# A change to a kernel

A Trainium2 kernel in raw Bass. Each change is traced through the code before it is run; then its result is given, and at the end why.

## The inputs

From the reference program:

~~~python
kernel_name = 'mk_adaln_ffn_d1_seqx_r8_2f0212'
~~~

The reference program's inputs, by name, type and shape:

~~~text
x: float32 [128, 32, 512]
itok_B_78_3631: int32 [128]
L0_cond_log_dt: float32 [32]
L0_cond_C: float32 [32, 64, 2]
L0_cond_log_A_real: float32 [32, 64]
L0_cond_A_imag: float32 [32, 64]
L0_cond_D: float32 [32]
L0_ffn_gate_w: float32 [1376, 512]
L0_ffn_up_w: float32 [1376, 512]
L0_ffn_down_w: float32 [512, 1376]
L0_ffn_gate_w_scale: float32 []
L0_ffn_up_w_scale: float32 []
L0_ffn_down_w_scale: float32 []
L0_ffn_gate_in_scale: float32 []
L0_ffn_up_in_scale: float32 []
L0_ffn_down_in_scale: float32 []
~~~

## The kernel

This version passes the check below. Lines that stand in the diff are not repeated here, as marked.

~~~python
from contextlib import ExitStack
import math
import numpy as np
# ... lines 4 to 9 stand in the diff
ACT = mybir.ActivationFunctionType
P = 128
B, C, L = 128, 32, 512
N = 64
I = 1376
HB = 4
NBLK = C // HB
TOK = HB * B
LB = L // P
# ... lines 19 to 25 stand in the diff
READ = 1
EMPTY = 2
UP20 = 2.0 ** 20
FLOOR = 1.5 * 2.0 ** 14
MAGIC = 1.5 * 2.0 ** 23
LOG2E = 1.4426950408889634
LN2_HI = 0.693145751953125
# ... lines 33 to 46 stand in the diff
        def sem(name):
            return ctx.enter_context(nc.semaphore(name))
        def bank(name):
            return ctx.enter_context(nc.psum_tensor(name, [P, 512], F32))
        gate_ps = [bank(f"gate_ps{i}") for i in range(2)]
        up_ps = [bank(f"up_ps{i}") for i in range(2)]
        down_ps = [bank(f"down_ps{i}") for i in range(2)]
        y_ps = [bank(f"y_ps{i}") for i in range(2)]
        wg = sb("wg", [P, LB, I], BF16)
# ... lines 56 to 62 stand in the diff
        lenf = sb("lenf", [P, B])
        mask = sb("mask", [P, LB, B])
# ... lines 65 to 109 stand in the diff
            if not (isinstance(v, int) and v <= 0):
                eng.wait_ge(s, v)
        block = ctx.enter_context(nc.Block())
        @block.sync
        def _(sp):
            sp.dma_start(prm[:], params).then_inc(params_in, 16)
            sp.dma_start(cst[:], consts).then_inc(consts_in, 16)
            sp.dma_start(scl[:], scales.partition_broadcast(P)).then_inc(scales_in, 16)
            sp.dma_start(leni[:], length.partition_broadcast(P)).then_inc(scales_in, 16)
# ... lines 119 to 144 stand in the diff
                load_x_t(g, par)
                load_toep(g, par)
            def turn(g, par, conv):
                at_least(sp, out_done, EMPTY + HB * (g - 1))
                store(g - 2, par)
                load_res(g, par)
                if conv:
                    next_conv(g + 2, par)
            next_conv(2, 0)
            next_conv(3, 1)
            with sp.Fori(0, (NBLK - 4) // 2) as j:
                turn(2 * j + 2, 0, True)
                turn(2 * j + 3, 1, True)
            turn(NBLK - 2, 0, False)
            turn(NBLK - 1, 1, False)
            sp.wait_ge(out_done, EMPTY + HB * (NBLK - 1))
            store(NBLK - 2, 0)
            for t in range(HB):
                sp.wait_ge(out_done, EMPTY + HB * (NBLK - 1) + t + 1)
                sp.dma_start(out[:, HB * (NBLK - 1) + t, :], osb[1][:, t, :]).then_inc(stored[1], 16)
            sp.wait_ge(stored[0], 16 * (NBLK // 2 + 1))
            sp.wait_ge(stored[1], 16 * (NBLK // 2 + HB))
        @block.gpsimd
        def _(pool):
            nc.gpsimd.memset(zrow[:], 0.0).then_inc(zeros_set, 1)
            pool.dma_start(wg[:], wg_d).then_inc(weights_in, 16)
            pool.dma_start(wu[:], wu_d).then_inc(weights_in, 16)
# ... lines 172 to 213 stand in the diff
                nc.scalar.activation(yc[q][:, 1, :], ym[q][:], ACT.Abs,
                                     scale=fac[:, R_UP20:R_UP20 + 1]).then_inc(yscaled, 1)
            def abs_prod(n, par, c):
                b = (par + c) % 2
                w = width(c)
# ... lines 219 to 225 stand in the diff
                    w = width(c)
                    if c:
                        abs_prod(n - 1, par, c - 1)
                    elif not first:
                        abs_prod(n - 1, 1 - par, CH - 1)
                    at_least(act, gate_ready, n + 1)
                    at_least(act, prod_done, n - 1)
                    nc.scalar.activation(sil[b][0:w, :], gate_ps[b][0:w, :], ACT.Silu,
# ... lines 234 to 266 stand in the diff
                for s in range(HB * c, HB * (c + 1)):
                    t, k = divmod(s, CH)
                    w = width(k)
                    if t == 0:
                        at_least(pe, hq_ready, CH * g + k + 1)
                    if k == 0:
                        at_least(pe, out_done, EMPTY + HB * g + t - 1)
                    mm = nc.tensor.matmul(down_ps[t % 2][:], hq[par][0:w, k, t * P:(t + 1) * P],
                                          wd[0:w, k, :], start=(k == 0), stop=(k == CH - 1))
                    if k == CH - 1:
                        mm.then_inc(down_ready, 1)
            def slots(g, par, half, down, ahead):
                for c in range(CH):
                    n = CH * g + c
                    b = (par + c) % 2
# ... lines 282 to 287 stand in the diff
                                              yq[par][:, 0, k, :], start=(k == 0), stop=(k == LB - 1))
                    mm.then_inc(gate_ready, 1)
                    at_least(pe, prod_done, n - 1)
                    for k in range(LB):
                        mm = nc.tensor.matmul(up_ps[b][0:w, :], wu[:, k, c * P:c * P + w],
                                              yq[par][:, 1, k, :], start=(k == 0), stop=(k == LB - 1))
                    mm.then_inc(up_ready, 1)
                    for step, h, distances in CONV_PLAN.get(c, ()):
                        if step <= ahead:
                            conv(g + step, (par + step) % 2, half + (1 if step == 2 else par), h, distances)
                    if down:
                        down_part(g - 1, 1 - par, c)
            for h in range(HB):
                conv(0, 0, 0, h, [0, 1, 3, 2])
            conv(1, 1, 0, 0, [0, 1, 3, 2])
            conv(1, 1, 0, 1, [0])
            pe.wait_ge(weights_in, 64)
            slots(0, 0, 0, False, 2)
            with pe.Fori(0, (NBLK - 4) // 2) as j:
                slots(2 * j + 1, 1, j, True, 2)
                slots(2 * j + 2, 0, j + 1, True, 2)
            slots(NBLK - 3, 1, (NBLK - 3) // 2, True, 2)
            slots(NBLK - 2, 0, (NBLK - 2) // 2, True, 1)
            slots(NBLK - 1, 1, None, True, 0)
            for c in range(CH):
                down_part(NBLK - 1, 1, c)
        @block.vector
        def _(dve):
            v = nc.vector
            done = [0]
            def link(ins):
                done[0] += 1
                ins.then_inc(chain, 1)
# ... lines 321 to 376 stand in the diff
            v.tensor_tensor(s(30), cr, s(27), ALU.mult)
            link(v.tensor_tensor(s(31), ci, s(26), ALU.mult))
            link(v.tensor_tensor(s(28), s(28), s(29), ALU.subtract))
            link(v.tensor_tensor(s(30), s(30), s(31), ALU.add))
            ai = pr[:, 2:3, :]
            v.tensor_tensor(s(32), s(9), s(9), ALU.mult)
            link(v.tensor_tensor(s(33), ai, ai, ALU.mult))
            link(v.tensor_tensor(s(32), s(32), s(33), ALU.add))
            link(v.reciprocal(s(32), s(32)))
            v.tensor_tensor(s(34), s(30), ai, ALU.mult)
            v.tensor_tensor(s(35), s(28), s(9), ALU.mult)
            v.tensor_tensor(s(36), s(30), s(9), ALU.mult)
            link(v.tensor_tensor(s(37), s(28), ai, ALU.mult))
            link(v.tensor_tensor(s(34), s(34), s(35), ALU.subtract))
            link(v.tensor_tensor(s(36), s(36), s(37), ALU.add))
            link(v.tensor_tensor(s(34), s(34), s(32), ALU.mult))
            link(v.tensor_tensor(s(36), s(36), s(32), ALU.mult))
            v.tensor_scalar(sm[0:N, 38, :], sm[0:N, 34, :], 2.0, None, ALU.mult)
            v.tensor_scalar(sm[0:N, 39, :], sm[0:N, 36, :], 2.0, None, ALU.mult)
# ... lines 396 to 428 stand in the diff
                at_least(dve, y_ready, m + 1)
                at_least(dve, yscaled, m - 1)
                v.tensor_tensor(ym[q][:], y_ps[q][:], mask[:].rearrange("p k b -> p (k b)"),
                                ALU.mult).then_inc(ym_done, 1)
            def magic_y(g, h):
                m = HB * g + h
                q = h % 2
# ... lines 436 to 452 stand in the diff
                    at_least(dve, xres_in[par], 16 * (half + 1))
                    at_least(dve, stored[par], 16 * (half + 1))
                at_least(dve, down_ready, READ + HB * g + t + 1)
                v.scalar_tensor_tensor(osb[par][:, t, :], down_ps[t % 2][:], f(S_DOWN), xres[par][:, t, :],
                                       ALU.mult, ALU.add).then_inc(out_done, 1)
            def slots(g, par, prev_half, first, ahead):
                for c in range(CH):
                    n = CH * g + c
                    b, w = (par + c) % 2, width(c)
                    before = (n - 1, par, g, c - 1) if c else (n - 1, 1 - par, g - 1, CH - 1)
                    lag = c > 0 or not first
                    if lag:
                        rounded_sum(before[0], before[1], before[3])
                    at_least(dve, silu_done, n + 1)
                    at_least(dve, up_ready, n + 1)
                    v.scalar_tensor_tensor(hv[b][0:w, :], up_ps[b][0:w, :], fac[0:w, S_UP:S_UP + 1], sil[b][0:w, :],
                                           ALU.mult, ALU.mult).then_inc(prod_done, 1)
                    if lag:
                        rounded(*before)
                    at_least(dve, prod_done, n + 1)
                    v.tensor_scalar(hv[b][0:w, :], hv[b][0:w, :], FP8_MAX, -FP8_MAX,
                                    ALU.min, ALU.max).then_inc(clip_done, 1)
                    if c in MASK_PLAN and MASK_PLAN[c][0] <= ahead:
                        mask_y(g + MASK_PLAN[c][0], MASK_PLAN[c][1])
                    if ahead and c in MAGIC_PLAN:
# ... lines 478 to 488 stand in the diff
                slots(2 * j + 1, 1, j, False, 2)
                slots(2 * j + 2, 0, j, False, 2)
            slots(NBLK - 3, 1, NBLK // 2 - 2, False, 2)
            slots(NBLK - 2, 0, NBLK // 2 - 2, False, 1)
            slots(NBLK - 1, 1, NBLK // 2 - 1, False, 0)
            last_n = CH * NBLK - 1
            rounded_sum(last_n, 1, CH - 1)
            rounded(last_n, 1, NBLK - 1, CH - 1)
            for t in range(HB):
                residual(NBLK - 1, 1, NBLK // 2 - 1, t)
CONV_PLAN = {
    8: [(2, 0, [0])], 9: [(2, 0, [1, 3])], 10: [(2, 0, [2]), (2, 1, [0])],
    0: [(1, 1, [1, 3])], 1: [(1, 1, [2])],
    2: [(1, 2, [0])], 3: [(1, 2, [1, 3])], 4: [(1, 2, [2]), (1, 3, [0])],
    5: [(1, 3, [1, 3])], 6: [(1, 3, [2])],
# ... lines 504 to 519 stand in the diff
    from concourse.bass_utils import run_bass_kernel_spmd
    a = {k: np.asarray(v) for k, v in inputs.items()}
    x = a["x"]
    xt = x.transpose(1, 2, 0).reshape(NBLK, HB, LB, P, B)[:, :, :, ::-1, :]
    xt = xt.transpose(0, 3, 1, 2, 4).reshape(NBLK, P, HB, L)
    def both(z):
        return np.concatenate([z.T, z.T], axis=0)
    params = np.concatenate([
        np.broadcast_to(a["L0_cond_log_dt"][None, :], (P, C)), both(a["L0_cond_log_A_real"]),
        both(a["L0_cond_A_imag"]), both(a["L0_cond_C"][..., 0]), both(a["L0_cond_C"][..., 1])], axis=1)
    scales = np.stack([a[f"L0_ffn_{n}"].reshape(()) for n in
                       ("gate_in_scale", "up_in_scale", "down_in_scale", "gate_w_scale", "up_w_scale", "down_w_scale")])
    def by_k(w):
        return w.T.reshape(LB, P, I).transpose(1, 0, 2)
    arrays = {
        "in_xT": xt, "in_x": x, "in_length": a["itok_B_78_3631"], "in_params": params, "in_consts": trig_constants(),
        "in_D": a["L0_cond_D"].reshape(1, C), "in_scales": scales,
        "in_gate": by_k(a["L0_ffn_gate_w"]), "in_up": by_k(a["L0_ffn_up_w"]), "in_down": a["L0_ffn_down_w"].T,
    }
    nc = bacc.Bacc("TRN2", target_bir_lowering=False, num_devices=1)
    arrays = {k: np.ascontiguousarray(z) for k, z in arrays.items()}
    args = [nc.dram_tensor(k, z.shape, mybir.dt.from_np(z.dtype), kind="ExternalInput").ap() for k, z in arrays.items()]
    args.append(nc.dram_tensor("out", (B, C, L), F32, kind="ExternalOutput").ap())
    adaln_ffn_kernel(nc, *args)
    r = run_bass_kernel_spmd(nc, [arrays], core_ids=[0])
    return r.results[0]["out"]
~~~

## The check

Each version is built for the chip and then run in the instruction-level simulator with its race detector on. The run must end, and the outputs must be finite and agree with the reference within bounds. A version can fail by a data race, a semaphore race, a deadlock, NaN or inf, wrong values, a read of memory that it has not written, or a refusal by the build. The simulator fills memory that was never written with NaN and refuses most reads of bytes that still belong to an earlier tile. The race detector takes semaphore waits and drains, with what follows from them, as order. Queue order serves between TensorE's matmuls and transposes, except in the row-tile case below; on another engine it does not order a compute instruction's write after an earlier compute instruction's read, whatever the distance. It also counts as data races, when nothing orders them, two engines on one PSUM bank and 32-partition quadrant, reads included; two matmuls from different row tiles of one tiling mode into one bank and quadrant; and two Pool instructions in which different Q7 cores both read or both write the same 16 partitions, the cores being counted from each operand's start partition. A wait on an engine's compute instruction covers its earlier compute instructions. Most reads of SBUF or PSUM bytes last written under another tensor's name are refused, padding included.

## Change 1, to the kernel above

~~~diff
--- before.py
+++ after.py
@@ -4,6 +4,7 @@
 import concourse.bass as bass
 from concourse import mybir
 F32 = mybir.dt.float32
+F32R = mybir.dt.float32r
 BF16 = mybir.dt.bfloat16
 I32 = mybir.dt.int32
 ALU = mybir.AluOpType
@@ -19,7 +20,7 @@
 CH = -(-I // P)
 TAIL = I - (CH - 1) * P
 KA, KB = 16, 32
-M = KB + 2 * KA
+M = KB + KA
 PADK = P - 1
 ROW = 640
 FP8_MAX = 448.0
@@ -33,14 +34,13 @@
 LN2_LO = 0.6931471805599453 - LN2_HI
 INV_2PI = 1.0 / (2 * math.pi)
 PI2_1 = 6.28125
-PI2_2 = round((2 * math.pi - PI2_1) * 2 ** 20) / 2 ** 20
-PI2_3 = 2 * math.pi - PI2_1 - PI2_2
+PI2_2 = 2 * math.pi - PI2_1
 PI_IN = 3.1415925
 def width(c):
     return P if c < CH - 1 else TAIL
 def adaln_ffn_kernel(nc, xT, xn, length, params, consts, dskip, scales, wg_d, wu_d, wd_d, out):
-    kpad = nc.dram_tensor("kpad_scratch", (C, ROW), F32, kind="Internal")
-    toep_d = bass.AP(kpad, 0, [[HB * ROW, NBLK], [1, P], [ROW, HB], [1, L]])
+    kpad = nc.dram_tensor("kpad_scratch", (2, C, ROW), F32R, kind="Internal")
+    toep_d = [bass.AP(kpad, i * C * ROW, [[HB * ROW, NBLK], [1, P], [ROW, HB], [1, L]]) for i in range(2)]
     with ExitStack() as ctx:
         def sb(name, shape, dt=F32):
             return ctx.enter_context(nc.sbuf_tensor(name, shape, dt))
@@ -56,7 +56,7 @@
         wu = sb("wu", [P, LB, I], BF16)
         wd = sb("wd", [P, CH, L], BF16)
         prm = sb("prm", [P, 5 * C])
-        cst = sb("cst", [P, 2 * M + LB])
+        cst = sb("cst", [P, M + 5 + LB])
         scl = sb("scl", [P, 6])
         dsk = sb("dsk", [1, C])
         leni = sb("leni", [P, B], I32)
@@ -65,45 +65,55 @@
         fac = sb("fac", [P, 10])
         R_GATE, R_UP, S_GATE, S_UP, S_DOWN, R_DOWN, T_UP, R_GATE20, R_UP20 = range(9)
         sm = sb("sm", [P, 40, C])
-        dec = sb("dec", [P, C, KB + KA])
-        e2 = sb("e2", [P, C, KB])
-        g1 = sb("g1", [P, C, KA])
-        g2 = sb("g2", [P, C, KA])
-        krow = sb("krow", [KA, C, KB])
-        zrow = sb("zrow", [C, P])
-        toep = [sb(f"toep{i}", [P, HB, L]) for i in range(2)]
+        zrow = sb("zrow", [C, P], F32R)
+        toep = [sb(f"toep{i}", [P, 2, HB, L], F32R) for i in range(2)]
+        xhi = [sb(f"xhi{i}", [P, L], F32R) for i in range(2)]
+        xlo = [sb(f"xlo{i}", [P, L], F32R) for i in range(2)]
         xt = [sb(f"xt{i}", [P, HB, L]) for i in range(2)]
         xres = [sb(f"xres{i}", [P, HB, L]) for i in range(2)]
         osb = [sb(f"osb{i}", [P, HB, L]) for i in range(2)]
         ym = [sb(f"ym{i}", [P, L]) for i in range(2)]
         yv = [sb(f"yv{i}", [P, 2, L]) for i in range(2)]
         yc = [sb(f"yc{i}", [P, 2, L]) for i in range(2)]
-        yt = [sb(f"yt{i}", [P, 2, L]) for i in range(2)]
+        yt = sb("yt", [P, 2, L])
         yq = [sb(f"yq{i}", [P, 2, LB, TOK], BF16) for i in range(2)]
         sil = [sb(f"sil{i}", [P, TOK]) for i in range(2)]
         hv = [sb(f"hv{i}", [P, TOK]) for i in range(2)]
         hc = [sb(f"hc{i}", [P, TOK]) for i in range(2)]
-        ht = [sb(f"ht{i}", [P, TOK]) for i in range(2)]
+        ht = sb("ht", [P, TOK])
         hq = [sb(f"hq{i}", [P, CH, TOK], BF16) for i in range(2)]
-        ang = osb[0][:].rearrange("p h l -> p (h l)").rearrange("p (c m) -> p c m", m=M)
-        turns = osb[1][:].rearrange("p h l -> p (h l)").rearrange("p (c m) -> p c m", m=M)
-        sinv = hq[1][:].rearrange("p k n -> p (k n)").bitcast(F32)[:, 0:C * M].rearrange("p (c m) -> p c m", m=M)
+        def inside(tile, lo, n, dt=F32):
+            flat = tile[:].rearrange("p a b -> p (a b)")
+            flat = flat if flat.dtype == dt else flat.bitcast(dt)
+            return flat[:, C * lo:C * (lo + n)].rearrange("p (c m) -> p c m", m=n)
+        ang, g1 = inside(osb[0], 0, M), inside(osb[0], M, KA)
+        turns, g2 = inside(osb[1], 0, M), inside(osb[1], M, KA)
+        dec, e2 = inside(hq[0], 0, M), inside(hq[0], M, KB)
+        esin, gcos, gsin = inside(hq[1], 0, KB), inside(hq[1], KB, KA), inside(hq[1], KB + KA, KA)
+        krow = [inside(xres[1], i * KB, KB, F32R)[0:KA] for i in range(2)]
         params_in, consts_in, scales_in = sem("params_in"), sem("consts_in"), sem("scales_in")
         weights_in = sem("weights_in")
+        xt_in = [sem(f"xt_in{i}") for i in range(2)]
         conv_in = [sem(f"conv_in{i}") for i in range(2)]
         xres_in = [sem(f"xres_in{i}") for i in range(2)]
         chain = sem("chain")
-        zeros_set, k_stored = sem("zeros_set"), sem("k_stored")
+        zeros_set, k_stored = sem("zeros_set"), [sem(f"k_stored{i}") for i in range(2)]
+        toep_first = [sem(f"toep_first{h}") for h in range(HB)]
+        parts_ready, decay_ready, gabs_ready = sem("parts_ready"), sem("decay_ready"), sem("gabs_ready")
         small_ang_ready, small_sin_ready = sem("small_ang_ready"), sem("small_sin_ready")
         ang_ready, sin_ready = sem("ang_ready"), sem("sin_ready")
         dec_arg_ready, dec_ready = sem("dec_arg_ready"), sem("dec_ready")
-        factors_ready, k_ready, kroabs_ready, kprod_ready = (
-            sem("factors_ready"), sem("k_ready"), sem("kroabs_ready"), sem("kprod_ready"))
+        pool_chain = sem("pool_chain")
+        e2_ready, g_ready, scales_ready = sem("e2_ready"), sem("g_ready"), sem("scales_ready")
+        k_ready, skip_added, khi_ready, klo_ready = (
+            sem("k_ready"), sem("skip_added"), sem("khi_ready"), sem("klo_ready"))
         gate_ready, up_ready, silu_done = sem("gate_ready"), sem("up_ready"), sem("silu_done")
         prod_done, clip_done, abs_ready = sem("prod_done"), sem("clip_done"), sem("abs_ready")
         t_done, hq_ready = sem("t_done"), sem("hq_ready")
         y_ready, ym_done, yscaled = sem("y_ready"), sem("ym_done"), sem("yscaled")
         ymagic_done, yt_done, yq_ready = sem("ymagic_done"), sem("yt_done"), sem("yq_ready")
+        yq_first = sem("yq_first")
+        xhi_ready, xlo_ready = sem("xhi_ready"), sem("xlo_ready")
         down_ready, out_done = sem("down_ready"), sem("out_done")
         stored = [sem(f"stored{i}") for i in range(2)]
         def at_least(eng, s, v):
@@ -119,26 +129,33 @@
             sp.dma_start(dsk[:], dskip).then_inc(scales_in, 16)
             sp.wait_ge(zeros_set, 1)
             for i in range(2):
-                rows = slice(i * C // 2, (i + 1) * C // 2)
-                sp.dma_start(kpad.ap()[rows, 0:PADK], zrow[rows, 0:PADK]).then_inc(stored[i], 16)
+                sp.dma_start(bass.AP(kpad, i * C * ROW, [[ROW, C], [1, PADK]]), zrow[:, 0:PADK]).then_inc(stored[i], 16)
             def load_x_t(g, par):
-                sp.dma_start(xt[par][:], xT[g]).then_inc(conv_in[par], 16)
+                sp.dma_start(xt[par][:], xT[g]).then_inc(xt_in[par], 16)
             def load_toep(g, par):
-                sp.dma_start(toep[par][:], toep_d[g]).then_inc(conv_in[par], 16)
+                for i in range(2):
+                    sp.dma_start(toep[par][:, i], toep_d[i][g]).then_inc(conv_in[par], 16)
             def load_res(g, par):
                 sp.dma_start(xres[par][:], xn[:, bass.ts(g, HB), :]).then_inc(xres_in[par], 16)
             def store(g, par):
                 sp.dma_start(out[:, bass.ts(g, HB), :], osb[par][:]).then_inc(stored[par], 16)
             load_x_t(0, 0)
             load_x_t(1, 1)
-            sp.wait_ge(kroabs_ready, 2)
-            sp.dma_start(bass.AP(kpad, PADK, [[KB, KA], [ROW, C], [1, KB]]), krow[:]).then_inc(k_stored, 16)
             sp.wait_ge(stored[0], 16)
             sp.wait_ge(stored[1], 16)
-            sp.wait_ge(k_stored, 16)
-            load_toep(0, 0)
+            half = C // 2
+            for b in range(2):
+                for i in range(2):
+                    sp.wait_ge((khi_ready, klo_ready)[i], b + 1)
+                    sp.dma_start(bass.AP(kpad, (i * C + b * half) * ROW + PADK, [[KB, KA], [ROW, half], [1, KB]]),
+                                 krow[i][:, b * half:(b + 1) * half, :]).then_inc(k_stored[b], 16)
+            sp.wait_ge(k_stored[0], 32)
+            for h in range(HB):
+                for i in range(2):
+                    sp.dma_start(toep[0][:, i, h], toep_d[i][0, :, h]).then_inc(toep_first[h], 16)
             load_toep(1, 1)
             load_res(0, 0)
+            sp.wait_ge(k_stored[1], 32)
             load_res(1, 1)
             def next_conv(g, par):
                 at_least(sp, y_ready, HB * (g - 1))
@@ -172,42 +189,112 @@
             pool.dma_start(wd[:, 0:CH - 1, :],
                            wd_d[0:(CH - 1) * P, :].rearrange("(k p) n -> p k n", p=P)).then_inc(weights_in, 16)
             pool.dma_start(wd[0:TAIL, CH - 1, :], wd_d[(CH - 1) * P:I, :]).then_inc(weights_in, 16)
-            def round_y(g, par, h):
+            count = [0]
+            def link(ins):
+                count[0] += 1
+                ins.then_inc(pool_chain, 1)
+                pool.wait_ge(pool_chain, count[0])
+            gp = nc.gpsimd
+            pool.wait_ge(consts_in, 16)
+            pool.wait_ge(decay_ready, 1)
+            gp.tensor_tensor(dec, sm[:, 14:15, :].rearrange("p o h -> p h o").broadcast_to([P, C, M]),
+                             cst[:, 0:M].rearrange("p (o m) -> p o m", o=1).broadcast_to([P, C, M]),
+                             ALU.mult).then_inc(dec_arg_ready, 1)
+            def s(i):
+                return sm[:, i, :]
+            link(gp.tensor_scalar(s(19), s(14), -87.0, None, ALU.max))
+            link(gp.tensor_scalar(s(20), s(19), LOG2E, MAGIC, ALU.mult, ALU.add))
+            link(gp.tensor_scalar(s(20), s(20), MAGIC, None, ALU.subtract))
+            for ln2 in (LN2_HI, LN2_LO):
+                link(gp.tensor_scalar(s(21), s(20), ln2, None, ALU.mult))
+                link(gp.tensor_tensor(s(19), s(19), s(21), ALU.subtract))
+            link(gp.tensor_scalar(s(22), s(19), 1.0 / math.factorial(7), None, ALU.mult))
+            for d in range(6, 0, -1):
+                link(gp.tensor_scalar(s(22), s(22), 1.0 / math.factorial(d), None, ALU.add))
+                link(gp.tensor_tensor(s(22), s(22), s(19), ALU.mult))
+            link(gp.tensor_scalar(s(23).bitcast(I32), s(20), 127.0, 2.0 ** 23, ALU.add, ALU.mult))
+            link(gp.tensor_tensor(s(22), s(22), s(23), ALU.mult))
+            link(gp.tensor_scalar(s(23), s(23), -1.0, None, ALU.add))
+            link(gp.tensor_tensor(s(24), s(22), s(23), ALU.add))
+            gp.tensor_scalar(s(25), s(24), 1.0, None, ALU.add).then_inc(parts_ready, 1)
+            pool.wait_ge(dec_ready, 1)
+            pool.wait_ge(sin_ready, 1)
+            gp.tensor_tensor(e2, esin, dec[:, :, 0:KB], ALU.mult).then_inc(e2_ready, 1)
+            def split_x(g, par, h):
+                m = HB * g + h
+                at_least(pool, xhi_ready, m + 1)
+                nc.gpsimd.tensor_tensor(xlo[h % 2][:], xt[par][:, h, :], xhi[h % 2][:].bitcast(F32),
+                                        ALU.subtract).then_inc(xlo_ready, 1)
+            def round_y(g, par, h, versions=2):
                 m = HB * g + h
                 q = h % 2
+                n = versions
                 at_least(pool, ymagic_done, m + 1)
-                nc.gpsimd.tensor_tensor(yt[q][:], yv[q][:], yc[q][:], ALU.add).then_inc(yt_done, 1)
+                nc.gpsimd.tensor_tensor(yt[:, 0:n], yv[q][:, 0:n], yc[q][:, 0:n], ALU.add).then_inc(yt_done, 1)
                 at_least(pool, yt_done, m + 1)
                 at_least(pool, up_ready, CH * (g - 1))
                 nc.gpsimd.tensor_tensor(
-                    yq[par][:, :, :, h * B:(h + 1) * B],
-                    yt[q][:].rearrange("p v (k b) -> p v k b", k=LB),
-                    yc[q][:].rearrange("p v (k b) -> p v k b", k=LB), ALU.subtract).then_inc(yq_ready, 1)
-            for g in (0, 1):
-                for h in range(HB):
-                    round_y(g, g, h)
-            with pool.Fori(0, (NBLK - 2) // 2) as j:
-                for h in range(HB):
-                    round_y(2 * j + 2, 0, h)
-                for h in range(HB):
-                    round_y(2 * j + 3, 1, h)
+                    yq[par][:, 0:n, :, h * B:(h + 1) * B],
+                    yt[:, 0:n].rearrange("p v (k b) -> p v k b", k=LB),
+                    yc[q][:, 0:n].rearrange("p v (k b) -> p v k b", k=LB), ALU.subtract).then_inc(yq_ready, 1)
+            def turn(g, par, ahead):
+                split_x(g, par, 2)
+                round_y(g, par, 0)
+                split_x(g, par, 3)
+                round_y(g, par, 1)
+                if ahead:
+                    split_x(g + 1, 1 - par, 0)
+                round_y(g, par, 2)
+                if ahead:
+                    split_x(g + 1, 1 - par, 1)
+                round_y(g, par, 3)
+            split_x(0, 0, 0)
+            split_x(0, 0, 1)
+            split_x(0, 0, 2)
+            round_y(0, 0, 0, 1)
+            split_x(0, 0, 3)
+            round_y(0, 0, 1, 1)
+            split_x(1, 1, 0)
+            round_y(0, 0, 2, 1)
+            split_x(1, 1, 1)
+            round_y(0, 0, 3, 1)
+            turn(1, 1, True)
+            with pool.Fori(0, (NBLK - 4) // 2) as j:
+                turn(2 * j + 2, 0, True)
+                turn(2 * j + 3, 1, True)
+            turn(NBLK - 2, 0, True)
+            turn(NBLK - 1, 1, False)
         @block.scalar
         def _(act):
+            act.wait_ge(dec_arg_ready, 1)
+            nc.scalar.activation(dec, dec, ACT.Exp).then_inc(dec_ready, 1)
             act.wait_ge(small_ang_ready, 1)
             nc.scalar.activation(sm[:, 12:14, :], sm[:, 10:12, :], ACT.Sin).then_inc(small_sin_ready, 1)
-            act.wait_ge(dec_arg_ready, 2)
-            nc.scalar.activation(dec[:], dec[:], ACT.Exp).then_inc(dec_ready, 1)
-            act.wait_ge(ang_ready, 1)
-            nc.scalar.activation(sinv, ang, ACT.Sin).then_inc(sin_ready, 1)
+            act.wait_ge(ang_ready, 2)
+            nc.scalar.activation(gcos, ang[:, :, KB:], ACT.Abs).then_inc(gabs_ready, 1)
+            nc.scalar.activation(esin, ang[:, :, 0:KB], ACT.Sin, bias=cst[:, M:M + 1]).then_inc(sin_ready, 1)
+            nc.scalar.activation(gsin, ang[:, :, KB:], ACT.Sin).then_inc(sin_ready, 1)
+            act.wait_ge(gabs_ready, 1)
+            nc.scalar.activation(gcos, gcos, ACT.Sin, bias=cst[:, M + 4:M + 5], scale=-1.0).then_inc(sin_ready, 1)
+            def split_x(g, par, half, h):
+                m = HB * g + h
+                if h == 0:
+                    at_least(act, xt_in[par], 16 * (half + 1))
+                at_least(act, y_ready, m - 1)
+                nc.scalar.copy(xhi[h % 2][:], xt[par][:, h, :]).then_inc(xhi_ready, 1)
+            split_x(0, 0, 0, 0)
+            split_x(0, 0, 0, 1)
             for i in range(2):
-                act.wait_ge(k_ready, 1)
-                nc.scalar.copy(krow[:, 16 * i:16 * i + 16, :],
-                               gate_ps[i][0:KA, :].rearrange("p (h b) -> p h b", b=KB)).then_inc(kprod_ready, 1)
+                act.wait_ge(skip_added, i + 1)
+                nc.scalar.copy(krow[0][:, 16 * i:16 * i + 16, :],
+                               gate_ps[i][0:KA, :].rearrange("p (h b) -> p h b", b=KB)).then_inc(khi_ready, 1)
             def scale_y(g, h):
                 m = HB * g + h
                 q = h % 2
                 at_least(act, ym_done, m + 1)
                 at_least(act, yq_ready, m - 1)
+                if isinstance(m, int) and 2 <= m < 2 + HB:
+                    act.wait_ge(yq_first, m - 1)
                 nc.scalar.activation(yv[q][:, 0, :], ym[q][:], ACT.Copy, scale=fac[:, R_GATE:R_GATE + 1])
                 nc.scalar.activation(yv[q][:, 1, :], ym[q][:], ACT.Copy, scale=fac[:, R_UP:R_UP + 1])
                 nc.scalar.activation(yc[q][:, 0, :], ym[q][:], ACT.Abs, scale=fac[:, R_GATE20:R_GATE20 + 1])
@@ -219,7 +306,7 @@
                 at_least(act, clip_done, n + 1)
                 at_least(act, hq_ready, n - 1)
                 nc.scalar.activation(hc[b][0:w, :], hv[b][0:w, :], ACT.Abs, scale=UP20).then_inc(abs_ready, 1)
-            def slots(g, par, first, ahead):
+            def slots(g, par, half, first, ahead):
                 for c in range(CH):
                     n = CH * g + c
                     b = (par + c) % 2
@@ -234,33 +321,51 @@
                                          scale=fac[0:w, S_GATE:S_GATE + 1]).then_inc(silu_done, 1)
                     if ahead and c in SCALE_PLAN:
                         scale_y(g + 1, SCALE_PLAN[c][1])
-            act.wait_ge(factors_ready, 1)
-            for h in range(HB):
-                scale_y(0, h)
-            slots(0, 0, True, 2)
-            with act.Fori(0, (NBLK - 2) // 2) as j:
-                slots(2 * j + 1, 1, False, 2)
-                slots(2 * j + 2, 0, False, 2)
-            slots(NBLK - 1, 1, False, 0)
+                    if c in SPLIT_PLAN and SPLIT_PLAN[c][0] <= ahead:
+                        step, h = SPLIT_PLAN[c]
+                        split_x(g + step, (par + step) % 2, half + (1 if step == 2 else par), h)
+            act.wait_ge(scales_ready, 1)
+            scale_y(0, 0)
+            split_x(0, 0, 0, 2)
+            scale_y(0, 1)
+            split_x(0, 0, 0, 3)
+            scale_y(0, 2)
+            split_x(1, 1, 0, 0)
+            scale_y(0, 3)
+            split_x(1, 1, 0, 1)
+            slots(0, 0, 0, True, 2)
+            with act.Fori(0, (NBLK - 4) // 2) as j:
+                slots(2 * j + 1, 1, j, False, 2)
+                slots(2 * j + 2, 0, j + 1, False, 2)
+            slots(NBLK - 3, 1, (NBLK - 3) // 2, False, 2)
+            slots(NBLK - 2, 0, (NBLK - 2) // 2, False, 1)
+            slots(NBLK - 1, 1, None, False, 0)
             abs_prod(CH * NBLK - 1, 1, CH - 1)
         @block.tensor
         def _(pe):
-            pe.wait_ge(factors_ready, 3)
+            pe.wait_ge(e2_ready, 1)
+            pe.wait_ge(g_ready, 1)
             for h in range(C):
                 last = nc.tensor.matmul(gate_ps[h // 16][0:KA, (h % 16) * KB:(h % 16 + 1) * KB],
-                                        g1[:, h, :], e2[:, h, :], start=True, stop=True)
+                                        g1[:, h], e2[:, h], start=True, stop=True)
                 if h == 0:
                     last.then_inc(down_ready, READ)
-            last.then_inc(k_ready, 1)
+                if h % 16 == 15:
+                    last.then_inc(k_ready, 1)
             def conv(g, par, half, h, distances):
                 m = HB * g + h
                 if distances[0] == 0:
-                    if h == 0:
-                        at_least(pe, conv_in[par], 32 * (half + 1))
+                    if isinstance(m, int) and m < HB:
+                        pe.wait_ge(toep_first[h], 32)
+                    elif h == 0:
+                        at_least(pe, conv_in[par], 32 * (half + par))
                     at_least(pe, ym_done, m - 1)
+                    at_least(pe, xlo_ready, m + 1)
                 for d in distances:
-                    last = nc.tensor.matmul(y_ps[h % 2][:, d * P:L], toep[par][:, h, d * P:(d + 1) * P],
-                                            xt[par][:, h, 0:L - d * P], start=(d == 0), stop=(d == 2))
+                    for part, x in ((0, xhi), (0, xlo), (1, xhi)):
+                        last = nc.tensor.matmul(y_ps[h % 2][:, d * P:L], toep[par][:, part, h, d * P:(d + 1) * P],
+                                                x[h % 2][:, 0:L - d * P], start=(d == 0 and part == 0 and x is xhi),
+                                                stop=(d == 2 and part == 1))
                 if d == 2:
                     last.then_inc(y_ready, 1)
             def down_part(g, par, c):
@@ -282,6 +387,8 @@
                     w = width(c)
                     if c == 0:
                         at_least(pe, yq_ready, HB * (g + 1))
+                        if isinstance(g, int) and g == 0:
+                            pe.wait_ge(yq_first, HB)
                     at_least(pe, silu_done, n - 1)
                     for k in range(LB):
                         mm = nc.tensor.matmul(gate_ps[b][0:w, :], wg[:, k, c * P:c * P + w],
@@ -321,56 +428,63 @@
                 dve.wait_ge(chain, done[0])
             def s(i, n=1):
                 return sm[:, i:i + n, :]
-            def minus_one(i_q, i_two_k, i_out, n):
-                link(v.tensor_tensor(s(i_out, n), s(i_q, n), s(i_two_k, n), ALU.mult))
-                link(v.scalar_tensor_tensor(s(i_out, n), s(i_two_k, n), -1.0, s(i_out, n), ALU.add, ALU.add))
-            def exp_parts(x, kf, r, q, two_k, n):
+            def exp_parts(x, kf, r, q, two_k):
                 link(v.tensor_scalar(x, x, -87.0, 88.0, ALU.max, ALU.min))
                 link(v.tensor_scalar(kf, x, LOG2E, MAGIC, ALU.mult, ALU.add))
                 link(v.tensor_scalar(kf, kf, MAGIC, None, ALU.subtract))
                 link(v.scalar_tensor_tensor(r, kf, -LN2_HI, x, ALU.mult, ALU.add))
                 link(v.scalar_tensor_tensor(r, kf, -LN2_LO, r, ALU.mult, ALU.add))
-                link(v.tensor_scalar(q, r, 1.0 / math.factorial(8), None, ALU.mult))
-                for d in range(7, 0, -1):
+                link(v.tensor_scalar(q, r, 1.0 / math.factorial(7), None, ALU.mult))
+                for d in range(6, 0, -1):
                     link(v.scalar_tensor_tensor(q, q, 1.0 / math.factorial(d), r, ALU.add, ALU.mult))
                 link(v.tensor_scalar(two_k.bitcast(I32), kf, 127.0, 2.0 ** 23, ALU.add, ALU.mult))
             v.memset(fac[:], 0.0).then_inc(out_done, EMPTY)
             dve.wait_ge(params_in, 16)
             pr = prm[:].rearrange("p (f h) -> p f h", f=5)
-            exp_parts(pr[:, 0:2, :], s(0, 2), s(2, 2), s(4, 2), s(6, 2), 2)
+            exp_parts(pr[:, 0:2, :], s(0, 2), s(2, 2), s(4, 2), s(6, 2))
             link(v.scalar_tensor_tensor(s(8, 2), s(4, 2), 1.0, s(6, 2), ALU.add, ALU.mult))
-            link(v.scalar_tensor_tensor(s(14), s(9), -1.0, s(8), ALU.mult, ALU.mult))
+            v.scalar_tensor_tensor(s(14), s(9), -1.0, s(8), ALU.mult, ALU.mult).then_inc(decay_ready, 1)
             link(v.tensor_tensor(s(15), pr[:, 2:3, :], s(8), ALU.mult))
-            link(v.tensor_scalar(s(16), s(15), 0.5, None, ALU.mult))
-            def reduce_angle(out_ap, a, t):
-                link(v.scalar_tensor_tensor(out_ap, t, -PI2_1, a, ALU.mult, ALU.add))
-                link(v.scalar_tensor_tensor(out_ap, t, -PI2_2, out_ap, ALU.mult, ALU.add))
-                link(v.scalar_tensor_tensor(out_ap, t, -PI2_3, out_ap, ALU.mult, ALU.add))
-            link(v.tensor_scalar(s(17, 2), s(15, 2), INV_2PI, MAGIC, ALU.mult, ALU.add))
-            link(v.tensor_scalar(s(17, 2), s(17, 2), MAGIC, None, ALU.subtract))
-            reduce_angle(s(10, 2), s(15, 2), s(17, 2))
-            v.tensor_scalar(s(10, 2), s(10, 2), PI_IN, -PI_IN, ALU.min, ALU.max).then_inc(small_ang_ready, 1)
             dve.wait_ge(consts_in, 16)
             def by_h(ap, m):
                 return ap.rearrange("p o h -> p h o").broadcast_to([P, C, m])
-            def by_m(lo, m):
-                return cst[:, lo:lo + m].rearrange("p (o m) -> p o m", o=1).broadcast_to([P, C, m])
-            v.tensor_tensor(dec[:, :, 0:KB], by_h(s(14), KB), by_m(0, KB), ALU.mult).then_inc(dec_arg_ready, 1)
-            v.tensor_tensor(dec[:, :, KB:], by_h(s(14), KA), by_m(KB, KA), ALU.mult).then_inc(dec_arg_ready, 1)
-            link(v.tensor_tensor(ang, by_h(s(15), M), by_m(0, M), ALU.mult))
-            link(v.scalar_tensor_tensor(turns, ang, INV_2PI, by_m(M, M), ALU.mult, ALU.add))
-            link(v.tensor_scalar(turns, turns, MAGIC, MAGIC, ALU.add, ALU.subtract))
-            reduce_angle(ang, ang, turns)
-            link(v.scalar_tensor_tensor(ang, by_m(M, M), 2 * math.pi, ang, ALU.mult, ALU.add))
-            v.tensor_scalar(ang, ang, PI_IN, -PI_IN, ALU.min, ALU.max).then_inc(ang_ready, 1)
-            exp_parts(s(14), s(20), s(21), s(22), s(23), 1)
-            minus_one(22, 23, 24, 1)
-            link(v.tensor_scalar(s(25), s(24), 1.0, None, ALU.add))
+            v.tensor_tensor(ang, by_h(s(15), M), cst[:, 0:M].rearrange("p (o m) -> p o m", o=1).broadcast_to([P, C, M]),
+                            ALU.mult)
+            link(v.tensor_scalar(s(16), s(15), 0.5, None, ALU.mult))
+            ang_b, ang_a, turns_b, turns_a = ang[:, :, 0:KB], ang[:, :, KB:], turns[:, :, 0:KB], turns[:, :, KB:]
+            v.tensor_scalar(turns_b, ang_b, INV_2PI, cst[:, M + 1:M + 2], ALU.mult, ALU.add)
+            v.tensor_scalar(turns_a, ang_a, INV_2PI, MAGIC, ALU.mult, ALU.add)
+            link(v.tensor_scalar(s(17, 2), s(15, 2), INV_2PI, MAGIC, ALU.mult, ALU.add))
+            v.tensor_scalar(turns_b, turns_b, MAGIC, MAGIC, ALU.add, ALU.subtract)
+            v.tensor_scalar(turns_a, turns_a, MAGIC, None, ALU.subtract)
+            link(v.tensor_scalar(s(17, 2), s(17, 2), MAGIC, None, ALU.subtract))
+            v.scalar_tensor_tensor(ang, turns, -PI2_1, ang, ALU.mult, ALU.add)
+            link(v.scalar_tensor_tensor(s(10, 2), s(17, 2), -PI2_1, s(15, 2), ALU.mult, ALU.add))
+            v.scalar_tensor_tensor(ang, turns, -PI2_2, ang, ALU.mult, ALU.add)
+            link(v.scalar_tensor_tensor(s(10, 2), s(17, 2), -PI2_2, s(10, 2), ALU.mult, ALU.add))
+            v.tensor_scalar(s(10, 2), s(10, 2), PI_IN, -PI_IN, ALU.min, ALU.max).then_inc(small_ang_ready, 1)
+            v.tensor_scalar(ang_a, ang_a, PI_IN, -PI_IN, ALU.min, ALU.max).then_inc(ang_ready, 1)
+            v.tensor_scalar(ang_b, ang_b, cst[:, M + 2:M + 3], cst[:, M + 3:M + 4], ALU.min, ALU.max).then_inc(ang_ready, 1)
+            def f(i):
+                return fac[:, i:i + 1]
+            def sc(i):
+                return scl[:, i:i + 1]
+            dve.wait_ge(scales_in, 48)
+            v.reciprocal(f(R_GATE), sc(0))
+            v.reciprocal(f(R_UP), sc(1))
+            v.reciprocal(f(R_DOWN), sc(2))
+            v.tensor_tensor(f(S_GATE), sc(0), sc(3), ALU.mult)
+            v.tensor_tensor(f(T_UP), sc(1), sc(4), ALU.mult)
+            link(v.tensor_tensor(f(S_DOWN), sc(2), sc(5), ALU.mult))
+            v.tensor_tensor(f(S_UP), f(T_UP), f(R_DOWN), ALU.mult)
+            v.tensor_scalar(f(R_GATE20), f(R_GATE), UP20, None, ALU.mult)
+            link(v.tensor_scalar(f(R_UP20), f(R_UP), UP20, None, ALU.mult))
+            dve.wait_ge(parts_ready, 1)
             dve.wait_ge(small_sin_ready, 1)
             link(v.scalar_tensor_tensor(s(26), s(13), -2.0, s(13), ALU.mult, ALU.mult))
+            v.tensor_tensor(s(27), s(12), s(25), ALU.mult)
             link(v.tensor_tensor(s(26), s(26), s(25), ALU.mult))
             link(v.tensor_tensor(s(26), s(26), s(24), ALU.add))
-            link(v.tensor_tensor(s(27), s(12), s(25), ALU.mult))
             cr, ci = pr[:, 3:4, :], pr[:, 4:5, :]
             v.tensor_tensor(s(28), cr, s(26), ALU.mult)
             v.tensor_tensor(s(29), ci, s(27), ALU.mult)
@@ -396,33 +510,25 @@
             v.tensor_scalar(sm[N:P, 38, :], sm[N:P, 36, :], 2.0, None, ALU.mult)
             link(v.tensor_scalar(sm[N:P, 39, :], sm[N:P, 34, :], -2.0, None, ALU.mult))
             dve.wait_ge(dec_ready, 1)
-            dve.wait_ge(sin_ready, 1)
-            v.tensor_tensor(e2[:], sinv[:, :, 0:KB], dec[:, :, 0:KB], ALU.mult).then_inc(factors_ready, 1)
-            v.tensor_tensor(g1[:], sinv[:, :, KB:KB + KA], by_h(s(38), KA), ALU.mult)
-            link(v.tensor_tensor(g2[:], sinv[:, :, KB + KA:M], by_h(s(39), KA), ALU.mult))
-            link(v.tensor_tensor(g1[:], g1[:], g2[:], ALU.add))
-            v.tensor_tensor(g1[:], g1[:], dec[:, :, KB:], ALU.mult).then_inc(factors_ready, 1)
-            def f(i):
-                return fac[:, i:i + 1]
-            def sc(i):
-                return scl[:, i:i + 1]
-            dve.wait_ge(scales_in, 48)
-            v.reciprocal(f(R_GATE), sc(0))
-            v.reciprocal(f(R_UP), sc(1))
-            v.reciprocal(f(R_DOWN), sc(2))
-            v.tensor_tensor(f(S_GATE), sc(0), sc(3), ALU.mult)
-            v.tensor_tensor(f(T_UP), sc(1), sc(4), ALU.mult)
-            link(v.tensor_tensor(f(S_DOWN), sc(2), sc(5), ALU.mult))
-            v.tensor_tensor(f(S_UP), f(T_UP), f(R_DOWN), ALU.mult)
-            v.tensor_scalar(f(R_GATE20), f(R_GATE), UP20, None, ALU.mult)
-            link(v.tensor_scalar(f(R_UP20), f(R_UP), UP20, None, ALU.mult))
+            dve.wait_ge(sin_ready, 3)
+            v.tensor_tensor(g1, gcos, by_h(s(38), KA), ALU.mult)
+            link(v.tensor_tensor(g2, gsin, by_h(s(39), KA), ALU.mult))
+            link(v.tensor_tensor(g1, g1, g2, ALU.add))
+            v.tensor_tensor(g1, g1, dec[:, :, KB:], ALU.mult).then_inc(g_ready, 1)
             link(v.tensor_copy(lenf[:], leni[:]))
             for k in range(LB):
-                last = v.tensor_scalar(mask[:, k, :], lenf[:], cst[:, 2 * M + k:2 * M + k + 1], None, ALU.is_gt)
+                last = v.tensor_scalar(mask[:, k, :], lenf[:], cst[:, M + 5 + k:M + 6 + k], None, ALU.is_gt)
             link(last)
-            v.tensor_copy(lenf[:, 0:1], lenf[:, 0:1]).then_inc(factors_ready, 1)
-            dve.wait_ge(kprod_ready, 2)
-            v.tensor_tensor(krow[0:1, :, 0], krow[0:1, :, 0], dsk[:], ALU.add).then_inc(kroabs_ready, 2)
+            v.tensor_copy(lenf[:, 0:1], lenf[:, 0:1]).then_inc(scales_ready, 1)
+            for i in range(2):
+                dve.wait_ge(k_ready, i + 1)
+                k0 = gate_ps[i][0:1, :].rearrange("p (h b) -> p h b", b=KB)[:, :, 0]
+                v.tensor_tensor(k0, k0, dsk[:, 16 * i:16 * i + 16], ALU.add).then_inc(skip_added, 1)
+            for i in range(2):
+                dve.wait_ge(khi_ready, i + 1)
+                v.tensor_tensor(krow[1][:, 16 * i:16 * i + 16, :],
+                                gate_ps[i][0:KA, :].rearrange("p (h b) -> p h b", b=KB),
+                                krow[0][:, 16 * i:16 * i + 16, :].bitcast(F32), ALU.subtract).then_inc(klo_ready, 1)
             def mask_y(g, h):
                 m = HB * g + h
                 q = h % 2
@@ -436,17 +542,23 @@
                 at_least(dve, yscaled, m + 1)
                 v.tensor_scalar(yv[q][:], yv[q][:], FP8_MAX, -FP8_MAX, ALU.min, ALU.max)
                 v.tensor_scalar(yc[q][:], yc[q][:], FLOOR, FP8_MAX * UP20, ALU.max, ALU.min).then_inc(ymagic_done, 1)
+            def first_up(h):
+                q = h % 2
+                dve.wait_ge(ymagic_done, h + 1)
+                link(v.tensor_tensor(ht[:], yv[q][:, 1], yc[q][:, 1], ALU.add))
+                v.tensor_tensor(yq[0][:, 1, :, h * B:(h + 1) * B], ht[:].rearrange("p (k b) -> p k b", k=LB),
+                                yc[q][:, 1].rearrange("p (k b) -> p k b", k=LB), ALU.subtract).then_inc(yq_first, 1)
             def rounded_sum(n, par, c):
                 b, w = (par + c) % 2, width(c)
                 at_least(dve, abs_ready, n + 1)
-                v.scalar_tensor_tensor(ht[b][0:w, :], hc[b][0:w, :], FLOOR, hv[b][0:w, :],
+                v.scalar_tensor_tensor(ht[0:w, :], hc[b][0:w, :], FLOOR, hv[b][0:w, :],
                                        ALU.max, ALU.add).then_inc(t_done, 1)
             def rounded(n, par, g, c):
                 b, w = (par + c) % 2, width(c)
                 at_least(dve, t_done, n + 1)
                 if c == 0:
                     at_least(dve, down_ready, READ + HB * (g - 1))
-                v.scalar_tensor_tensor(hq[par][0:w, c, :], hc[b][0:w, :], FLOOR, ht[b][0:w, :],
+                v.scalar_tensor_tensor(hq[par][0:w, c, :], hc[b][0:w, :], FLOOR, ht[0:w, :],
                                        ALU.max, ALU.subtract, reverse1=True).then_inc(hq_ready, 1)
             def residual(g, par, half, t):
                 if t == 0:
@@ -478,11 +590,12 @@
                         magic_y(g + 1, MAGIC_PLAN[c][1])
                     if not first and c in OUT_SLOTS:
                         residual(g - 1, 1 - par, prev_half, OUT_SLOTS.index(c))
+            mask_y(0, 0)
             for h in range(HB):
-                mask_y(0, h)
-                if h:
-                    magic_y(0, h - 1)
-            magic_y(0, HB - 1)
+                if h < HB - 1:
+                    mask_y(0, h + 1)
+                magic_y(0, h)
+                first_up(h)
             mask_y(1, 0)
             slots(0, 0, None, True, 2)
             with dve.Fori(0, (NBLK - 4) // 2) as j:
@@ -504,16 +617,20 @@
 }
 MASK_PLAN = {10: (2, 0), 1: (1, 1), 4: (1, 2), 6: (1, 3)}
 SCALE_PLAN = {0: (1, 0), 2: (1, 1), 5: (1, 2), 7: (1, 3)}
+SPLIT_PLAN = {6: (2, 0), 8: (2, 1), 1: (1, 2), 3: (1, 3)}
 MAGIC_PLAN = {1: (1, 0), 3: (1, 1), 6: (1, 2), 8: (1, 3)}
 OUT_SLOTS = [3, 6, 9, 10]
 def trig_constants():
-    t = np.zeros((P, 2 * M + LB), np.float32)
+    t = np.zeros((P, M + 5 + LB), np.float32)
     t[:, 0:KB] = np.arange(KB)
-    t[:, KB:KB + KA] = KB * np.arange(KA)
-    t[:, KB + KA:M] = KB * np.arange(KA)
-    t[0:N, M:M + KB] = 0.25
-    t[:, M + KB:M + KB + KA] = 0.25
-    t[:, 2 * M:] = np.arange(P)[:, None] + P * np.arange(LB)[None, :]
+    t[:, KB:M] = KB * np.arange(KA)
+    phase = np.where(np.arange(P) < N, math.pi / 2, 0.0)
+    t[:, M] = phase
+    t[:, M + 1] = phase / (2 * math.pi)
+    t[:, M + 2] = PI_IN - phase
+    t[:, M + 3] = -PI_IN - phase
+    t[:, M + 4] = math.pi / 2
+    t[:, M + 5:] = np.arange(P)[:, None] + P * np.arange(LB)[None, :]
     return t
 def kernel(**inputs):
     import concourse.bacc as bacc
~~~

### Trace

1. Hunks in order.
- F32R added. M goes from 64 to 48. PI2_3 dropped.
- kpad becomes (2, C, ROW) F32R, with two toep_d views.
- cst shrinks. dec, e2, g1, g2 and krow become views of hq, osb and xres.
- toep gains a hi/lo axis. xhi and xlo are new. yt and ht drop from two buffers to one.
- Many semaphores are new.
- SP: zero fill per half, stores per channel half, toep_first[h].
- Pool: dec arguments, a small exp, e2, split_x, and a new round_y order.
- ACT: Exp first, separate Sin calls, split_x, khi copies, yq_first waits.
- PE: waits for e2 and g, k_ready twice, three matmuls per distance.
- DVE: reordered setup, dskip added in PSUM, klo, first_up, single ht.
- SPLIT_PLAN and the constants.

2. Space, in bytes per partition. Weights 11008+11008+11264=33280; toep 32768; xhi and xlo 8192; xt, xres and osb 49152; ym 4096; yv and yc 16384; yt 4096; yq 16384; sil, hv and hc 12288; ht 2048; hq 22528. That is 201216. Then prm 640, sm 5120, mask 2048, lenf and leni 1024, zrow 512, cst 228, scl 24, dsk 128, fac 40, for 210980. The Trainium skill's SBUF page leaves about 208 KiB, so it fits by about 1,800.

3. Views. ang and g1 take 32*(48+16)=2048 fp32, exactly osb[0]. dec and e2 take 32*80*4=10240 of hq[0]'s 11264. esin, gcos and gsin take 8192 bytes of hq[1]. The krow halves take 1024 fp32 each, filling xres[1]. Are these freed before reuse? `load_res(1, 1)` follows both k_stored waits. DVE's first hq and osb writes follow its k_ready waits, which PE gives after e2_ready and g_ready. Those in turn cover the Pool, ACT and DVE reads.

4. Setup on DVE. `ang` is written, then a link on s(16) covers it. The turns writes are closed by the link on s(17,2), and the two reduction steps by the s(10,2) links. The phase is pi/2 on partitions below 64, and clamps at ±PI_IN-phase keep the Sin argument in range. gcos becomes sin(pi/2-|a|)=cos a. Pool's s(19..25) are linked one by one, and DVE waits `parts_ready`. s(24)=q*2^k+(2^k-1) matches the removed minus_one.

5. PSUM in setup. k_ready reaches 1 at h=15, when PE leaves gate_ps[0]. DVE edits k0 there, and ACT copies only after skip_added 1. DVE's klo waits khi_ready i+1. Bank 0 and bank 1 are each handed over in turn. klo has one PSUM input. PE reuses gate_ps only after yq_ready 4, which follows DVE work issued after klo.

6. DRAM path. The largest Toeplitz offset is 127+511=638, and written columns run to 638. Group 1 uses channels 4 to 7, inside the first half. Channels 16 and up load after `sp.wait_ge(k_stored[1], 32)`. conv_in counts: g=1 waits 32, g=2 waits 32*(1+0)=32, g=3 waits 64, each equal to full loads.

7. Splits. xhi for m waits y_ready m-1, so conv m-2 has finished. That conv waited xlo_ready m-1, so Pool's read has finished too. xt is reloaded for g at y_ready 4(g-1), after the convs of g-2. For par 1, step 1 passes half+1, which is right for g+1.

8. Startup deadlock? Pool split m=2 needs ACT's third split, after scale_y(0,0), which needs only conv 0. scale_y m=2 needs yq_ready 1 and yq_first 1; Pool's round 0 follows split 2, and DVE's first_up(0) follows magic 0. scale_y m=3 needs round 1, which follows split 3, already issued by ACT. Nothing closes a cycle.

9. conv flags. d=0 with xhi starts the 512-column bank, the other products accumulate, and d=2 part 1 ends it. hi*hi + hi*lo + lo*hi is the intended sum.

10. Single ht. rounded(n-1) reads ht in slot n and rounded_sum(n) writes it in slot n+1. The latter waits `abs_ready, n + 1`. ACT's abs waited clip_done n+1, and the clip was issued on DVE after rounded(n-1). A wait on a compute instruction covers earlier compute instructions of its engine, so the reuse is ordered. In first_up(h+1), `dve.wait_ge(ymagic_done, h + 1)` at the next h names a DVE instruction issued after first_up(h)'s read. Also ordered.

11. Single yt on Pool. round_y(m) is: wait ymagic_done m+1; write yt (yt_done); wait yt_done m+1; read yt into yq (yq_ready). Does anything order the yt write of m after the yt read of m-1? That needs yq_ready m, or a later Pool instruction, to be known complete. ymagic_done m+1 comes from magic_y(m), after yscaled m+1, and scale_y(m) has `at_least(act, yq_ready, m - 1)`, which covers only round m-2. With two yt buffers that was enough; with one it falls one round short.

12. First trip by hand. Round 0 reads yt[:, 0:1] and increments yq_ready to 1. Pool then does split_x(0,0,3) and waits ymagic_done 2. That value needs yscaled 2; scale_y(0,1) has at_least value 0, so it waits for no round. The DVE chain also includes mask_y(0,2), needing y_ready 3 and xlo_ready 3. xlo 3 comes from split m=2, issued before round 0. The later split m=3 feeds only xlo 4. DVE's first_up waits ymagic_done, not yq_ready. So round 1's write to yt has no edge from round 0's read.

13. Middle trip. For m=4g, PE's `at_least(pe, yq_ready, HB * (g + 1))` in the slots of g-1 reaches ACT through gate_ready, so that m is ordered. For m=4g+1, known yq_ready is only 4g, while 4g+1 is needed. The split between the two rounds is for m=4g+3 and is not awaited. The pair repeats there. The up_ready wait sits after the yt write.

14. Could queue order serve? The check grants no queue order for a compute instruction's write after an earlier compute instruction's read outside TensorE. The GPSIMD page says consecutive Pool instructions are no barrier between cores. Matching partitions keep the values likely right on one core, but the detector asks for a wait or drain, and none is printed.

15. Other places: yv and yc rewritten at m=2..5 wait yq_first m-1, covering first_up. PE waits yq_first 4 before using the up half of group 0.

16. Weighing: space, views, PSUM handovers, startup order and arithmetic hold. The unordered pair on yt, met already at rounds 0 and 1 of the first group, is independent of schedule. The forecast is a data race on Pool's yt.

Verdict before the run: it fails with a data race (chance of passing: 14 in 100).

### Result

The version was refused by the build.

~~~text
ValueError: only gpsimd can initiate dmas that cast (dtypes that differ, or float32r to float32r), but attempted to cast in_=AP(tensor=SBTensorHandle(name='zrow', shape=VecI64([32, 128]), dtype=dt.float32r, base_partition=0, manual_sbuf_range=None, manual_base_name=None, donated_from=None), offset=0, ap=[[128, 32], [1, 127]], const_val=None, runtime_checks=(), dep_tracking_offset=None) to out=AP(tensor=DRamTensorHandle(name='kpad_scratch', shape=VecI64([2, 32, 640]), dtype=dt.float32r, base_partition=0, manual_sbuf_range=None, manual_base_name=None, donated_from=None), offset=0, ap=[[640, 32], [1, 127]], const_val=None, runtime_checks=(), dep_tracking_offset=None)
  line 660, in kernel: adaln_ffn_kernel(nc, *args)
  line 123, in adaln_ffn_kernel: @block.sync
  line 132, in _: sp.dma_start(bass.AP(kpad, i * C * ROW, [[ROW, C], [1, PADK]]), zrow[:, 0:PADK]).then_inc(stored[i], 16)
~~~

## Trying a fix

The message says that only gpsimd may start a DMA that casts, and that float32r to float32r counts as a cast. Its names are `zrow`, [32, 128], and `kpad_scratch`, [2, 32, 640], both float32r. The call is the zero fill `zrow[:, 0:PADK]`, issued by `sp`. The change set this off by declaring `kpad` and `zrow` as F32R. Three more printed DMAs on `sp` have the slip: the store from `krow[i]` and both loads into `toep`, in `load_toep` and in the `toep_first` loop. A repair can give each of these DMAs one plain 4-byte dtype on both sides. Declaring `kpad` and `zrow` as F32, and viewing `krow` and `toep` as F32 at the DMA only, moves the same bits. The hi and lo values stay rounded by their F32R writers, and the matmuls still read F32R tiles. Moving the DMAs to gpsimd would instead disturb its order and semaphores.

~~~diff
--- before.py
+++ after.py
@@ -40,5 +40,5 @@
     return P if c < CH - 1 else TAIL
 def adaln_ffn_kernel(nc, xT, xn, length, params, consts, dskip, scales, wg_d, wu_d, wd_d, out):
-    kpad = nc.dram_tensor("kpad_scratch", (2, C, ROW), F32R, kind="Internal")
+    kpad = nc.dram_tensor("kpad_scratch", (2, C, ROW), F32, kind="Internal")
     toep_d = [bass.AP(kpad, i * C * ROW, [[HB * ROW, NBLK], [1, P], [ROW, HB], [1, L]]) for i in range(2)]
     with ExitStack() as ctx:
@@ -66,5 +66,5 @@
         R_GATE, R_UP, S_GATE, S_UP, S_DOWN, R_DOWN, T_UP, R_GATE20, R_UP20 = range(9)
         sm = sb("sm", [P, 40, C])
-        zrow = sb("zrow", [C, P], F32R)
+        zrow = sb("zrow", [C, P])
         toep = [sb(f"toep{i}", [P, 2, HB, L], F32R) for i in range(2)]
         xhi = [sb(f"xhi{i}", [P, L], F32R) for i in range(2)]
@@ -135,5 +135,5 @@
             def load_toep(g, par):
                 for i in range(2):
-                    sp.dma_start(toep[par][:, i], toep_d[i][g]).then_inc(conv_in[par], 16)
+                    sp.dma_start(toep[par][:, i].bitcast(F32), toep_d[i][g]).then_inc(conv_in[par], 16)
             def load_res(g, par):
                 sp.dma_start(xres[par][:], xn[:, bass.ts(g, HB), :]).then_inc(xres_in[par], 16)
@@ -149,9 +149,9 @@
                     sp.wait_ge((khi_ready, klo_ready)[i], b + 1)
                     sp.dma_start(bass.AP(kpad, (i * C + b * half) * ROW + PADK, [[KB, KA], [ROW, half], [1, KB]]),
-                                 krow[i][:, b * half:(b + 1) * half, :]).then_inc(k_stored[b], 16)
+                                 krow[i][:, b * half:(b + 1) * half, :].bitcast(F32)).then_inc(k_stored[b], 16)
             sp.wait_ge(k_stored[0], 32)
             for h in range(HB):
                 for i in range(2):
-                    sp.dma_start(toep[0][:, i, h], toep_d[i][0, :, h]).then_inc(toep_first[h], 16)
+                    sp.dma_start(toep[0][:, i, h].bitcast(F32), toep_d[i][0, :, h]).then_inc(toep_first[h], 16)
             load_toep(1, 1)
             load_res(0, 0)
~~~

All four DMA forms become F32 to F32, so the cast refusal ends; sizes, semaphore counts and the space total stay as they are. The build might still object that an F32R matmul reads bytes which a plain F32 DMA wrote. Behind that stands the race of step 11: Pool rewrites the single `yt` with no wait on the previous round's read. That edge is still missing, so a data race is the likelier outcome. Chance of passing: 12 in 100.

The patched version failed with a data race.

~~~text
RaceCondition: Single-core race (core 0)
WRITE(yt) without proper synchronization with prior op READ(yt) which is Pool instruction #42, but this WRITE is only synchronized with Pool instructions through #41.
Prior Instruction I-270 :  PL TensorTensor wait:S[yt_done]>=1 out=[dt.bfloat16@yq0_set:[[4096, 128], [512, 4], [1, 128]]] in=[dt.float32@yt_set:[[1024, 128], [1, 512]], dt.float32@yc0_set:[[1024, 128], [1, 512]]] op=AluOpType.subtract  update:S[yq_ready]++1
Current Instruction I-274 :  PL TensorTensor wait:S[ymagic_done]>=2 out=[dt.float32@yt_set:[[1024, 128], [1, 512]]] in=[dt.float32@yv1_set:[[1024, 128], [1, 512]], dt.float32@yc1_set:[[1024, 128], [1, 512]]] op=AluOpType.add  update:S[yt_done]++1
~~~

### A second try, on top of the first

The first fault is gone: the build now accepts the F32 DMAs. The race that it hid, foretold in steps 11 and 12, shows. The current instruction, I-274, is round 1's add into `yt`; it waits `ymagic_done` 2. The prior one, I-270, is round 0's subtract, Pool instruction #42; it reads `yt` and raises `yq_ready`. The message says that the write is ordered only through #41. The nearest wait, `at_least(act, yq_ready, m - 1)` in `scale_y`, is 0 for m = 1 and covers only round m - 2 later, which sufficed for two buffers. The single `yt` needs the end of round m - 1, which is `yq_ready` at m. That wait belongs on Pool before the add in `round_y`, which every round passes. Raising the count on ACT would also hold back its writes to `yv` and `yc`.

~~~diff
--- before.py
+++ after.py
@@ -231,4 +231,5 @@
                 n = versions
                 at_least(pool, ymagic_done, m + 1)
+                at_least(pool, yq_ready, m)
                 nc.gpsimd.tensor_tensor(yt[:, 0:n], yv[q][:, 0:n], yc[q][:, 0:n], ALU.add).then_inc(yt_done, 1)
                 at_least(pool, yt_done, m + 1)
~~~

Rounds 0 to m - 1 each raise `yq_ready` once, so the wait for m covers exactly the last read of `yt`. Those increments come from earlier Pool instructions, so no cycle can close, and no space is added. The single `ht` is already ordered, and the counts of `xt_in`, `conv_in` and `stored` agree with their loads. The remaining risk is a later hidden race, an objection to float32r, or its precision against the bounds. Chance of passing: 72 in 100.

The patched version passed the check.

The run confirms both repairs together: F32 views at the SP transfers, and Pool's wait on its previous round. The passing result was not obtained on a chip. The patches cure both faults. They give up only the overlap of a round's add into `yt` with the previous round's subtract. No further place to mend shows: the single `ht` passed with no added wait, as step 10 argued.

## Why change 1 failed

Two rules decide the case. The first is a build rule on the transfer's dtypes. The Trainium skill's DMA page agrees with it: a float32r source is read as float32, so a float32r destination always casts, and casts are SWDGE only. Before the change, `kpad`, `krow`, `zrow` and `toep` were all F32, so the SP copies were plain.

The second rule belongs to the fault that the refusal hid. In the check, queue order outside TensorE does not place a compute instruction's write after an earlier compute instruction's read; a wait or a drain, or what follows from them, must. The message reports this missing order and no wrong value, and step 14 expected the values to be likely right, since each core works on matching partitions. The added wait makes the order explicit. Before the change, `yt[q]` alternated between two buffers, so a write had to follow the read of round m - 2 only, and ACT's `at_least(act, yq_ready, m - 1)` reached Pool through `yscaled` and `ymagic_done`.

The trace in hindsight. Step 1 noted "kpad becomes (2, C, ROW) F32R", and step 6 traced the DRAM path for offsets and counts only. Neither asked whether an `sp` DMA may carry float32r on both sides. The declarations of `kpad`, `zrow` and `toep`, next to `sp.dma_start`, together with the DMA page's cast rule, showed the refusal before any run.

Steps 11, 12 and 14 named the race on `yt`, and the first try's run, the first in which a program was built, reported it at the rounds that step 12 gave. The patched version adds `at_least(pool, yq_ready, m)` directly before the write.

Step 10 holds: the patched version leaves the `ht` order as it was and passed. Step 16 ranked the race first, though a build refusal precedes any race.

To carry over. When a change gives a DRAM or SBUF tensor the dtype float32r, list each DMA that touches it and its issuing engine: even float32r to float32r counts as a cast, which only gpsimd may start. When a change drops a buffer from two to one, check that each write is ordered after the reads of the round just before. Where nothing orders it, as for `yt`, add a wait that does; where the existing waits already do, as for `ht`, nothing needs to be added.
